# A change to a kernel

A Trainium2 kernel in raw Bass. Each change is traced through the code before it is run; then its result is given, and at the end why.

## The inputs

From the reference program:

~~~python
kernel_name = 'mk_recurrent_d2_jaxref_r8_6437e5'
~~~

The reference program's inputs, by name, type and shape:

~~~text
L0_attn_hidden_states: float32 [4, 1024, 256]
L0_attn_Wq: float32 [256, 256]
L0_attn_bq: float32 [256]
L0_attn_Wk: float32 [128, 256]
L0_attn_bk: float32 [128]
L0_attn_Wv: float32 [128, 256]
L0_attn_bv: float32 [128]
L0_attn_Wo: float32 [256, 256]
L0_attn_bo: float32 [256]
L0_attn_rand_matrix: float32 [8, 16]
L0_ffn_wg: float32 [8, 256]
L0_ffn_w1: float32 [8, 256, 352]
L0_ffn_w2: float32 [8, 176, 256]
L1_attn_Wq: float32 [256, 256]
L1_attn_bq: float32 [256]
L1_attn_Wk: float32 [256, 256]
L1_attn_bk: float32 [256]
L1_attn_Wv: float32 [256, 256]
L1_attn_bv: float32 [256]
L1_attn_Wo: float32 [256, 256]
L1_attn_bo: float32 [256]
L1_ffn_gate_w: float32 [16, 256]
L1_ffn_expert_gate_up: float32 [16, 352, 256]
L1_ffn_expert_down: float32 [16, 256, 176]
L1_ffn_shared_gate_up: float32 [1408, 256]
L1_ffn_shared_down: float32 [256, 704]
L1_ffn_shared_gate_vec: float32 [1, 256]
~~~

## The kernel

This version passes the check below. Parts that the changes do not touch are left out, as marked.

~~~python
from contextlib import ExitStack, contextmanager
import concourse.bass as bass
from concourse import mybir
F32 = mybir.dt.float32
F32R = mybir.dt.float32r
BF16 = mybir.dt.bfloat16
ALU = mybir.AluOpType
ACT = mybir.ActivationFunctionType
AX = mybir.AxisListType
P = 128
BATCH, SEQ, HID = 4, 1024, 256
TOKENS = BATCH * SEQ
TILES = TOKENS // P
# ... lines 14 to 20 left out
SHARE = -2.0 * (HEADS // KV_HEADS) / D
# ... lines 22 to 28 left out
E0, TOP0 = 8, 2
E1, TOP1 = 16, 4
# ... lines 31 to 35 left out
WE = KT * WU + 2 * HID
WT = 2 * KT * P + HID
# ... lines 38 to 43 stand in the diff
QK_TILES = 2 * HID // P
# ... lines 45 to 47 left out
SPAN = SEQ // CHUNK
@contextmanager
def phase(nc, shared=None):
# ... lines 51 to 59 left out
    def __init__(self):
        super().__init__()
        self.numbers = []
    def clear(self, nc):
        numbers = sorted(self.numbers)
        first = 0
# ... lines 66 to 69 left out
def new_semaphore(nc, ctx, name):
    handle = ctx.enter_context(nc.semaphore(name))
    ctx.numbers.append(handle.num)
    return handle
class Steps:
    def __init__(self, eng, sem):
        self.eng, self.sem, self.n, self.base = eng, sem, 0, 0
    def link(self, ins):
        self.n += 1
        ins.then_inc(self.sem, 1)
        self.eng.wait_ge(self.sem, self.base + self.n)
def three_passes(pe, out, w_hi, w_lo, x_hi, x_lo, kt, first=True, last=True, check=False):
# ... lines 82 to 96 left out
def split_weights(nc, tag, pairs, loads, scale=(), shared=None):
# ... lines 98 to 103 left out
        def _(sp):
            for dst, src in loads:
                sp.dma_start(dst, src).then_inc(w_in, 16)
        @block.vector
        def _(dve):
            dve.wait_ge(w_in, 16 * len(loads))
            for dst, src, factor in scale:
                dve.tensor_scalar(dst, src, factor, None, ALU.mult).then_inc(scaled, 1)
            if scale:
                dve.wait_ge(scaled, len(scale))
            for raw, hi, lo in pairs:
                dve.tensor_copy(hi, raw).then_inc(hi_done, 1)
            for n, (raw, hi, lo) in enumerate(pairs):
                dve.wait_ge(hi_done, n + 1)
                dve.tensor_tensor(lo, raw, hi.bitcast(F32), ALU.subtract).then_inc(lo_done, 1)
            if pairs:
                dve.wait_ge(lo_done, len(pairs))
def in_steps(eng, *stages, tiles=TILES, first=None, beside=None):
    most = max(lag for lag, _ in stages)
    first = first or POS_TILES
# ... lines 124 to 143 left out
def spans(arena, *shapes):
    first = 0
    for shape in shapes:
        n = 1
        for d in shape:
            n *= d
        names = " ".join("abc"[:len(shape)])
        yield arena[:, first:first + n].rearrange(f"p ({names}) -> p {names}", **dict(zip("abc", shape)))
        first += n
# ... lines 153 to 159 stand in the diff
        def sem(name):
            return new_semaphore(nc, ctx, f"{tag}_{name}")
        self.E, self.TOP, self.guard, self.NT, self.OWNED = E, TOP, guard, NT, owned
        self.SOFT, self.CHOICE, self.CUM, self.PLACE = 4, 7, 6, 7 + 2 * TOP
# ... lines 164 to 176 stand in the diff
        self.steps, self.shifted, self.soft_done, self.cum_done, self.prefix_done, self.prefix_out, self.rank_done, self.slots_done = (
            sem(x) for x in ("steps", "shifted", "soft_done", "cum_done", "prefix_done", "prefix_out", "rank_done", "slots_done"))
# ... lines 179 to 189 left out
        T, E, TOP = TILES, self.E, self.TOP
        r = Steps(dve, self.steps)
        logits, left, used, cum, same, rank, wts = self.logits, self.left, self.used, self.cum, self.same, self.rank, self.wts
        top, one, total, need, whole, more, ends, base = (self.top, self.one, self.total, self.need, self.whole, self.more, self.ends,
                                                          self.base)
# ... lines 195 to 296 left out
def scatter(pool, routing, rows, xs_dram, sent, m):
    (t, k), i = divmod(m, routing.TOP), m % len(sent)
    if m == 0:
        pool.wait_ge(routing.slots_done, 1)
# ... lines 301 to 307 stand in the diff
    BESIDE, RING = 3 * POS_TILES, 18
    QUADS, PAIRS = TILES // GROUP, TILES // PAIR
    with phase(nc) as (ctx, block):
        def sem(name):
            return new_semaphore(nc, ctx, f"fa_{name}")
        def sb(name, shape, dt=F32):
            return ctx.enter_context(nc.sbuf_tensor(f"fa_{name}", shape, dt))
        def ps(name, shape, n):
            return [ctx.enter_context(nc.psum_tensor(f"fa_{name}{i}", shape, F32)) for i in range(n)]
# ... lines 317 to 324 left out
        ones = sb("ones", [2, P], F32R)
# ... lines 326 to 332 stand in the diff
         v_out, bias_part, rot_parts, rot_done, sq_done, n2_done, norm_done, norm_part, inv_done, rotT_done, rotT_out, p_done, p_out,
         turns_part, turns_done, apart_done, sine_done, sines_done, A_done, centred, weighed_done, sums_done, out_done, ones_done) = (
            sem(x) for x in (
# ... lines 336 to 339 left out
        x_in = [sem(f"x_in{g}") for g in range(QUADS)]
        w_in, ident_in, bias_in, trig_in, rblk_in, sums_in, ids_in = (sem(x) for x in (
# ... lines 342 to 348 stand in the diff
        assert routing.PREFIX - 1 > 17 and routing.PIECES > 31
# ... lines 350 to 357 left out
        def _(sp):
            def fill(g):
                sp.dma_start(x_sb[:, GROUP * g:GROUP * (g + 1), :],
                             x_v[GROUP * g:GROUP * (g + 1)].rearrange("t p n -> p t n")).then_inc(x_in[g], 16)
# ... lines 362 to 368 stand in the diff
                        empty(0, t)
            def empty_late(t, i, b):
                empty(1, t)
            def store(t, i, b):
                seq = sp.snap(b) if not isinstance(b, int) else b
                sp.wait_ge(out_done, t + 1)
                sp.dma_start(o_dram[bass.ds(seq, 1), :, i * P:(i + 1) * P, :].rearrange("b h s d -> s (b h) d"),
                             out[:, i % 2, :].rearrange("p (h d) -> p h d", d=D)).then_inc(stored[i % 2], 16)
            for g in range(QUADS):
                fill(g)
# ... lines 379 to 385 stand in the diff
            for i in range(2):
                sp.wait_ge(stored[i], 8 * TILES)
        @block.vector
        def _(dve):
# ... lines 390 to 397 left out
            def inverse_root(g):
                some = mean_rstd[:, GROUP * g:GROUP * (g + 1), 1]
                dve.wait_ge(root_done, g + 1)
                dve.reciprocal(some, some).then_inc(rstd_done, 1)
# ... lines 402 to 408 stand in the diff
                two = slots(q)
                dve.tensor_tensor(XT_lo[:, two, :], psT[q % 2][:, :].rearrange("p (t n) -> p t n", t=PAIR), XT_hi[:, two, :].bitcast(F32),
                                  ALU.subtract).then_inc(lo_done, 1)
# ... lines 412 to 465 left out
            def beside(n):
# ... lines 467 to 472 left out
                if n < QUADS:
# ... lines 474 to 480 stand in the diff
            dve.wait_ge(bias_in, 16)
            s = Steps(dve, bias_part)
# ... lines 483 to 566 left out
        def _(pool):
            def rotate(t, i, b):
# ... lines 569 to 574 left out
                for half in range(2):
                    sin_i = sin[:, i, half * RF:half * RF + RF].unsqueeze(1).broadcast_to([P, QK_HEADS, RF])
                    other = (1 - half) * RF
                    pool.tensor_tensor(b3[:, :, half * RF:half * RF + RF], q3[:, :, other:other + RF], sin_i, ALU.mult)\
                        .then_inc(rot_parts, 1)
# ... lines 580 to 586 stand in the diff
                if 0 <= n - 2 < TILES:
# ... lines 588 to 595 left out
        def _(pe):
# ... lines 597 to 600 left out
            def transpose(q):
                pe.wait_ge(xn_done, PAIR * (q + 1))
                if q >= 2:
                    pe.wait_ge(lo_done, q - 1)
                for t in range(PAIR * q, PAIR * (q + 1)):
                    for k in range(KT):
                        at = (t - PAIR * q) * HID + k * P
                        ins = pe.transpose(psT[q % 2][:, at:at + P], rows[:, t, k * P:(k + 1) * P], ident[:])
                ins.then_inc(xT_done, 1)
# ... lines 610 to 651 left out
            for n in range(TILES + 12):
                if 0 <= n - 1 < PAIRS:
                    transpose(n - 1)
                if n == PREFIXED:
                    pe.wait_ge(sums_in, 32)
                    pe.wait_ge(lo_done, PAIRS)
                    routing.sum_prefixes(pe, psT[0], before, every)
# ... lines 659 to 665 stand in the diff
                        stage(n - lag, (n - lag) % POS_TILES, (n - lag) // POS_TILES)
class Buffers:
    RAW, SB, XR, YR = 2, 4, 4, 4
    def __init__(self, nc, ctx, tag, arena, OB, OT):
        self.OB = OB
        self.raw, self.wo, self.bo, self.o_st, self.oT, self.s_sb, self.xs, self.ys = spans(
            arena, (self.RAW, WE), (KT, HID), (HID,), (OB, HID), (OT, HID), (self.SB, HID), (self.XR, HID), (self.YR, HID))
        self.wo_in, self.bo_in = new_semaphore(nc, ctx, f"{tag}_wo_in"), new_semaphore(nc, ctx, f"{tag}_bo_in")
        self.raw_in = [new_semaphore(nc, ctx, f"{tag}_raw_in{i}") for i in range(self.RAW)]
        self.staged = [new_semaphore(nc, ctx, f"{tag}_staged{i}") for i in range(OB)]
    def load(self, sp, o_tile, wo_dram, bo_dram, w_dram):
        for t in range(self.OB):
            src = o_tile(t)
            sp.dma_start(self.o_st[:, t, :].rearrange("p (g n) -> p g n", g=src.shape[1]), src).then_inc(self.staged[t], 16)
        sp.dma_start(self.wo, wo_dram).then_inc(self.wo_in, 16)
        for i in range(self.RAW):
            sp.dma_start(self.raw[:, i, :], w_dram[i]).then_inc(self.raw_in[i], 16)
        sp.dma_start(self.bo, bo_dram.partition_broadcast(P)).then_inc(self.bo_in, 16)
class Early(Buffers):
    WB = 3
    def __init__(self, nc, ctx, arena):
        super().__init__(nc, ctx, "early", arena, 2, TILES // E1)
        self.X, = spans(arena, (2, KT, CHUNK))
        self.w_raw, = spans(arena[:, self.RAW * WE:], (MIDS, WT))
# ... lines 690 to 696 stand in the diff
    FIRST = POS_TILES * -(-(E + 2) // POS_TILES)
    def projected(n):
        return range(PAIR * n, PAIR * (n + 1)) if 0 <= n < E else ()
    with phase(nc) as (ctx, block):
        def sem(name):
            return new_semaphore(nc, ctx, f"{tag}_{name}")
        def sb(name, shape, dt=F32):
            return ctx.enter_context(nc.sbuf_tensor(f"{tag}_{name}", shape, dt))
# ... lines 705 to 710 left out
        xs, ys, raw, wo, bo = bufs.xs, bufs.ys, bufs.raw, bufs.wo, bufs.bo
        o_st, oT, s_sb = bufs.o_st, bufs.oT, bufs.s_sb
# ... lines 713 to 722 left out
        place_T, place_Y = ({x: k for k, x in enumerate(turns)} for turns in (turns_T, turns_Y))
        assert all(place[k, t] % 2 == t % 2 for place in (place_T, place_Y) for k, t in place if k == "x")
        (xT_done, xhi_done, xlo_done, up_done, silu_done, h_done, hT_done, hhi_done, hlo_done, down_done, y_out) = (
# ... lines 726 to 745 stand in the diff
                    for i in range(SB):
# ... lines 747 to 753 left out
                for t in projected(n):
# ... lines 755 to 757 left out
                    src = o_tile(t)
# ... lines 759 to 767 stand in the diff
            def load_owner(t, i, b):
# ... lines 769 to 790 left out
            def transpose(t, i, b):
                pe.wait_ge(x_in[i % XR], (t - i % XR) * 4 + 16)
                free(turns_T, place_T["x", t], xlo_done, oT_out)
                for k in range(KT):
                    ins = pe.transpose(psT[i % 2][:, k * P:(k + 1) * P], xs[:, i % XR, k * P:(k + 1) * P], ident[:])
                ins.then_inc(xT_done, 1)
# ... lines 797 to 881 left out
        def _(dve):
# ... lines 883 to 895 left out
            def h_low(t, i, b):
# ... lines 897 to 899 left out
                dve.tensor_tensor(h_lo[:, i % 2, :], psH[i % 2][:, 0:P], h_hi[:, i % 2, 0:P].bitcast(F32), ALU.subtract)
# ... lines 901 to 907 stand in the diff
                        dve.wait_ge(kept[t % SB], t // SB * 16)
                    dst = s_sb[:, t % SB, :] if s_keep is None else s_keep[:, t, :]
                    dve.scalar_tensor_tensor(dst, psY[place_Y["o", t] % 2][:, 0:HID], scale, bo, ALU.mult, ALU.add).then_inc(s_out, 1)
                if n < E:
                    dve.wait_ge(hiw_done, n + 1)
                    dve.tensor_tensor(w_lo[:, n, :], raw[:, n % RAW, :], w_hi[:, n, :].bitcast(F32), ALU.subtract).then_inc(low_done, 1)
            dve.memset(h[:, :, P:2 * P], 0.0).then_inc(h_blank, 1)
# ... lines 915 to 924 stand in the diff
    assert BUFS == TPC == QK_TILES and R == BUFS
    NV = HID + RW1
    with phase(nc, shared) as (ctx, block):
        def sem(name):
            return new_semaphore(nc, ctx, f"gp_{name}")
        def sb(name, shape, dt=F32):
            return ctx.enter_context(nc.sbuf_tensor(f"gp_{name}", shape, dt))
        def ps(name, shape, n):
            return [ctx.enter_context(nc.psum_tensor(f"gp_{name}{i}", shape, F32)) for i in range(n)]
# ... lines 934 to 939 left out
        count, aggr_step = tile_statistics(nc, ctx, "ln1", x_sb, mean_rstd)
# ... lines 941 to 949 left out
        def steps(*stages):
            for n in range(TILES + max(lag for lag, _ in stages)):
                for lag, stage in stages:
                    if lag <= n < TILES + lag:
                        stage(n - lag)
        def columns(XT, t, k=slice(None)):
            return XT[:, k, t // TPC % RING, t % TPC * P:t % TPC * P + P]
        @block.gpsimd
# ... lines 958 to 971 stand in the diff
                dve.wait_ge(first_done, t + 1)
                a = c[:, t % BUFS, :]
                dve.scalar_tensor_tensor(a, y[:, t % R, 1, :], wts[:, t, 1:2], a, ALU.mult, ALU.add).then_inc(comb_done, 1)
# ... lines 975 to 1003 left out
            def qk_low_half(k):
# ... lines 1005 to 1008 left out
                dve.scalar_tensor_tensor(qk_lo[:, m, :], psK[m][:], bias_qk[:, m:m + 1], qk_hi[:, m, :].bitcast(F32),
                                         ALU.add, ALU.subtract).then_inc(qklo_out, 1)
            dve.wait_ge(pads_done, BUFS)
            steps((5, inverse_root), (BASE, normalise), (BASE + 1, low_half), (1, combine), (BASE + 2, values), (3, residual),
                  (BASE + QK_LAG + 1, qk_low_half))
# ... lines 1014 to 1020 stand in the diff
            def gate(t):
                act.wait_ge(comb_done, t + 1)
# ... lines 1023 to 1050 left out
        def _(pe):
            def transpose(t):
                pe.wait_ge(xn_done, t + 1)
                if t >= 2:
                    pe.wait_ge(lo_done, t - 1)
                for k in range(KT):
                    ins = pe.transpose(psT[t % 2][:, k * P:(k + 1) * P], x_sb[:, t, k * P:(k + 1) * P], ident[:])
                ins.then_inc(xT_done, 1)
# ... lines 1059 to 1072 left out
                             lambda j: XT_lo[:, j, g % RING, :], KT).then_inc(qk_done, 1)
# ... lines 1074 to 1079 stand in the diff
            def save(t):
# ... lines 1081 to 1087 left out
            def store_qk(k):
                (g, m), b = divmod(k, QK_TILES), k // POS_TILES
                side, rows = m // KT, slice(m % KT * P, m % KT * P + P)
                first = g % SPAN * CHUNK
                sp.wait_ge(qklo_out, k + 1)
# ... lines 1093 to 1099 stand in the diff
                sp.wait_ge(saved[i], 16 * len(range(i, CHUNKS, RING)))
# ... lines 1101 to 1107 stand in the diff
            return new_semaphore(nc, ctx, f"{tag}_{name}")
        def sb(name, shape, dt=F32):
            return ctx.enter_context(nc.sbuf_tensor(f"{tag}_{name}", shape, dt))
        R, raw, X = len(got), early.w_raw, early.X
        w_hi, w_lo = sb("w_hi", [P, NM, WT], F32R), sb("w_lo", [P, NM, WT], F32R)
# ... lines 1113 to 1121 left out
        g_in, stored = ([[sem(f"{n}{i}_{q}") for q in range(TPC)] for i in range(2)] for n in ("g_in", "stored"))
# ... lines 1123 to 1129 left out
        def _(sp):
# ... lines 1131 to 1135 left out
            def residual(t):
                g, q = divmod(t, TPC)
                if g >= 2:
# ... lines 1139 to 1150 stand in the diff
                for t in range(g * TPC, (g + 1) * TPC):
# ... lines 1152 to 1168 stand in the diff
                act.wait_ge(w_in[w], 16)
                act.activation(w_hi[:, w, :], raw[:, w, :], ACT.Copy).then_inc(hiw_done, 1)
# ... lines 1171 to 1181 left out
            def high(g, j):
                n, b = g * NM + j, (g * NM + j) % 2
                act.wait_ge(h_done, n + 1)
                if n >= 2:
# ... lines 1186 to 1192 stand in the diff
            def gate(t):
                act.wait_ge(comb_done, t + 1)
# ... lines 1195 to 1305 left out
def causal_attention(nc, qk_dram, v_dram, ident, mask_qk, ident_b, m_dram, ao_dram, logits, before, every, tile_ids, pos, wts, te,
                     sig, rows, xs_dram, sent, early, o_tile, wo_dram, bo_dram, w_dram):
    SLOTS, PTS, LAG = 3, 3, 2
    with phase(nc) as (ctx, block):
        def sem(name):
            return new_semaphore(nc, ctx, f"ca_{name}")
        def sb(name, shape, dt=F32):
            return ctx.enter_context(nc.sbuf_tensor(f"ca_{name}", shape, dt))
# ... lines 1314 to 1316 left out
        PT = sb("PT", [P, PTS, GH, CHUNK])
# ... lines 1318 to 1321 left out
        steps = [(c, kt, max(kt * P - c * CHUNK, 0)) for c in range(SPAN) for kt in range((c + 1) * TPC)]
        NS = len(steps)
        cut_steps = [s for s, (c, kt, _) in enumerate(steps) if kt * P >= c * CHUNK]
        WHOLE, FIRST = 7, NU * 7 // 16
# ... lines 1326 to 1336 left out
        waited = sb("waited", [1, PTS + 1])
# ... lines 1338 to 1347 left out
        stack_in = [sem(f"stack_in{i}") for i in range(SLOTS)]
# ... lines 1349 to 1360 stand in the diff
            at = n * NS + s + FRONT
            return at if at < PIECES else None
        @block.gpsimd
        def _(pool):
            pool.memset(QS[:, 0, :, :].bitcast(F32), 0.0).then_inc(zeros_done, 1)
# ... lines 1366 to 1423 left out
        def _(pool):
# ... lines 1425 to 1427 left out
            for slot in range(1, SLOTS):
                for stack in (QS, KS):
# ... lines 1430 to 1444 stand in the diff
                cuts(n)
            for s in sent:
                pool.wait_ge(s, 16 * TILES * TOP1 // len(sent))
# ... lines 1448 to 1629 left out
def build(nc, a, out):
    x_v = a["x"].rearrange("(t p) n -> t p n", p=P)
    out_v = out.rearrange("b (t p) n -> (b t) p n", p=P)
    def dram(name, shape):
        return nc.dram_tensor(name, shape, F32, kind="Internal").ap()
    s1_dram = dram("s1_scratch", [TILES, P, HID])
# ... lines 1636 to 1638 left out
    m_dram = dram("m_scratch", [2, GH * POS_TILES, P])
# ... lines 1640 to 1647 stand in the diff
    with Scope() as top:
        top.callback(top.clear, nc)
        def sb(ctx, name, shape, dt=F32):
            return ctx.enter_context(nc.sbuf_tensor(name, shape, dt))
        ident = sb(top, "ident", [P, P])
        pos = [sb(top, f"pos{n}", [P, TILES, k], mybir.dt.uint32) for n, k in enumerate((TOP0, TOP1))]
# ... lines 1654 to 1661 stand in the diff
            return ap.rearrange("(a n) -> a n", a=1)
        with ExitStack() as held:
            mean_rstd = sb(held, "mean_rstd", [P, TILES, 2])
            logits = sb(held, "logits", [P, TILES, RW1])
            before, every = sb(held, "before", [P, P]), sb(held, "every", [P, P])
# ... lines 1667 to 1678 stand in the diff
                def o_tile0(t):
                    return o_rows[t // POS_TILES, t % POS_TILES]
                with Scope() as c2:
                    c2.callback(c2.clear, nc)
                    w_hi, w_lo = sb(c2, "ffn0_hi", [P, E0, WE], F32R), sb(c2, "ffn0_lo", [P, E0, WE], F32R)
# ... lines 1684 to 1690 stand in the diff
                wqk = [sb(first, f"wqk1_{half}", [P, KT, 2 * HID], F32R) for half in ("hi", "lo")]
                wvr = [sb(first, f"wvr1_{half}", [P, KT, HID + RW1], F32R) for half in ("hi", "lo")]
                b_raw, bias_qk, bias_v = (sb(first, "b_raw", [P, QK_TILES]), sb(first, "bias_qk", [P, QK_TILES]),
                                          sb(first, "bias_v", [P, HID]))
                with phase(nc) as middle:
                    split_weights(nc, "w1", [(w_raw[:, :, 0:2 * HID], wqk[0][:], wqk[1][:]),
                                             (w_raw[:, :, 2 * HID:], wvr[0][:], wvr[1][:])],
                                  [(w_raw[:], a["wqkvr1"]), (b_raw[:], a["bias_qk1"]),
# ... lines 1699 to 1710 stand in the diff
            def load_shared(sp):
                for g in range(2):
                    for k in range(KT):
# ... lines 1714 to 1722 stand in the diff
        done = new_semaphore(nc, ctx, "mk_done")
        @block.gpsimd
        def _(pool):
            for m in (ident_b, mask_qk):
                pool.memset(m[:, :], 0.0).then_inc(filled, 1)
            pool.wait_ge(filled, 2)
            pool.affine_select(out=ident_b[:, :], in_=ident_b[:, :], compare_op=ALU.not_equal, fill=1.0, base=0,
                               pattern=[[-1, P]], channel_multiplier=1).then_inc(done, 1)
            diagonal = mask_qk[:, P:2 * P]
            pool.affine_select(out=diagonal, in_=diagonal, compare_op=ALU.is_ge, fill=NEG, base=0,
                               pattern=[[-1, P]], channel_multiplier=1).then_inc(done, 1)
            pool.wait_ge(done, 2)
    return done
def kernel(**inputs):
# ... lines 1737 to 1746 left out
        for first in (0, P // 2):
# ... lines 1748 to 1763 left out
    rblk = np.zeros((P, P // D, RF), np.float32)
# ... lines 1765 to 1769 left out
    a["cos"] = np.concatenate([np.cos(angle), np.cos(angle)], -1).astype(np.float32)
# ... lines 1771 to 1776 stand in the diff
    a["shared1"] = in_tiles(sgu[:SHARED].T, sgu[SHARED:].T, w["L1_ffn_shared_down"].T)
# ... lines 1778 to 1790 left out
~~~

## The check

Each version is built for the chip and then run in the instruction-level simulator with its race detector on. The run must end, and the outputs must be finite and agree with the reference within bounds. A version can fail by a data race, a semaphore race, a deadlock, NaN or inf, wrong values, a read of memory that it has not written, or a refusal by the build. The simulator fills memory that was never written with NaN and refuses most reads of bytes that still belong to an earlier tile.

## Change 1, to the kernel above

~~~diff
--- before.py
+++ after.py
@@ -38,6 +38,9 @@
 W0 = HID + 2 * KV_HEADS * D + E0
 SLOTS0, SLOTS1 = TOKENS * TOP0 // P + E0 - 1, TOKENS * TOP1 // P + E1 - 1
 EMPTY = [-(-s // TILES) for s in (SLOTS0, SLOTS1)]
+TOPS = (TOP0, TOP1)
+WIDE = [HID + 2 * k for k in TOPS]
+BATCH_OF_TILES = 16
 GH = 4
 GROUPS = HEADS // GH
 STRIP, VW = 32, D + 1
@@ -153,7 +156,7 @@
 def tile_of(ap, t):
     return ap[:, bass.ds(t, 1), :].rearrange("p a n -> p (a n)")
 class Routing:
-    def __init__(self, nc, ctx, tag, logits, E, TOP, guard, NT, owned, tile_ids, pos, wts, te):
+    def __init__(self, nc, ctx, tag, logits, E, TOP, guard, NT, owned, tile_ids, extra, pos, wts, te, room=None):
         T = TILES
         def sb(name, shape, dt=F32):
             return ctx.enter_context(nc.sbuf_tensor(f"{tag}_{name}", shape, dt))
@@ -164,13 +167,16 @@
         self.PREFIX = self.SOFT + TOP * self.CHOICE + self.CUM + 1
         self.PIECES = self.PREFIX - 1 + self.PLACE + owned
         self.logits, self.tile_ids, self.pos, self.wts, self.te = logits, tile_ids, pos, wts, te
-        self.left, self.used, self.cum = (sb(x, [P, T, E]) for x in ("left", "used", "cum"))
+        if room is None:
+            self.left, self.used, self.cum = (sb(x, [P, T, E])[:, :, :] for x in ("left", "used", "cum"))
+        else:
+            self.left, self.used, self.cum = spans(room, (T, E), (T, E), (T, E))
         self.same = [sb(f"same{k}", [P, T, E]) for k in range(TOP)]
         self.rank = sb("rank", [P, E])
         self.top, self.one, self.total = sb("top", [P, T]), sb("one", [P, T]), sb("total", [P, T])
         self.need, self.whole, self.more, self.ends, self.base = (sb(x, [P, E]) for x in ("need", "whole", "more", "ends", "base"))
         self.prefix = sb("prefix", [P, 2 * E])
-        self.pos_f = sb("pos_f", [P, T, TOP])
+        self.pos_f = extra[:, :, 0:TOP]
         self.owner_f = sb("owner_f", [1, NT])
         self.owner = self.used[0:1, :, :].rearrange("p t e -> p (t e)")
         assert -(-NT // owned) * E <= T * E
@@ -301,7 +307,7 @@
     if m >= len(sent):
         pool.wait_ge(sent[i], m // len(sent) * 16)
     pool.indirect_dma_start(xs_dram, bass.IndirectOffsetOnAxis(routing.pos[:, t, k:k + 1], 0), rows[:, t, :], None).then_inc(sent[i], 16)
-def first_attention(nc, a, x_v, x_sb, rows, mean_rstd, xs_dram, logits, w_raw, w_all, bias, cos, sin, rblk, ident,
+def first_attention(nc, a, x_v, x_sb, rows, later, mean_rstd, xs_dram, logits, w_raw, w_all, bias, cos, sin, rblk, ident,
                     before, every, tile_ids, o_dram, pos, wts, te, sent):
     NQ, NQK, NV = HEADS * D, QK_HEADS * D, KV_HEADS * D
     BATCHED, GROUP, PAIR = 4, 4, 2
@@ -326,7 +332,7 @@
         b_hi, b_lo, b_two = sb("b_hi", [2, W0], F32R), sb("b_lo", [2, W0]), sb("b_two", [2, W0], F32R)
         A = sb("A", [P, 2, HEADS, KV_HEADS])
         out = sb("out", [P, 2, NQ])
-        blank = sb("blank", [P, HID])
+        blank = sb("blank", [P, max(WIDE)])
         psT, psO = ps("psT", [P, CHUNK], 2), ps("psO", [P, CHUNK], 2)
         psQ, psV, psR, psP = (ps(x, [P, CHUNK], 1)[0] for x in ("psQ", "psV", "psR", "psP"))
         (eps_done, root_done, rstd_done, xn_done, xT_done, hi_done, lo_done, logits_out, whi_done, wlo_done, qk_done, qk_out, v_done,
@@ -342,7 +348,8 @@
             "w_in", "ident_in", "bias_in", "trig_in", "rblk_in", "sums_in", "ids_in"))
         emptied, stored = [sem("emptied0"), sem("emptied1")], [sem("stored0"), sem("stored1")]
         count, aggr_step = tile_statistics(nc, ctx, "ln0", x_sb, mean_rstd)
-        routing = Routing(nc, ctx, "r0", logits, E0, TOP0, 1e-20, SLOTS0, 3, tile_ids, pos, wts, te)
+        routing = Routing(nc, ctx, "r0", logits, E0, TOP0, 1e-20, SLOTS0, 3, tile_ids, rows[:, :, HID:], pos, wts, te,
+                          w_raw[:, :, :].rearrange("p k n -> p (k n)"))
         ROUTED = {18: range(0, 9), 19: range(9, 17), 20: range(17, routing.PREFIX - 1), 22: range(routing.PREFIX - 1, 31),
                   23: range(31, routing.PIECES)}
         PREFIXED, SENT = 21, BESIDE
@@ -362,7 +369,7 @@
             def empty(layer, t):
                 wide = EMPTY[layer]
                 sp.dma_start(xs_dram[layer].rearrange("(p t) n -> p t n", p=P)[:, bass.ds(t * wide, wide), :],
-                             blank[:, :].unsqueeze(1).broadcast_to([P, wide, HID])).then_inc(emptied[layer], 16)
+                             blank[:, 0:WIDE[layer]].unsqueeze(1).broadcast_to([P, wide, WIDE[layer]])).then_inc(emptied[layer], 16)
             def beside(n):
                 if 1 <= n <= 8:
                     for t in range(4 * (n - 1), 4 * n):
@@ -379,7 +386,9 @@
             sp.dma_start(before, a["before"]).then_inc(sums_in, 16)
             sp.dma_start(every, a["every"]).then_inc(sums_in, 16)
             sp.dma_start(tile_ids, a["tile_ids"].rearrange("(a n) -> a n", a=1)[:, 0:SLOTS1]).then_inc(ids_in, 16)
-            sp.wait_ge(ones_done, 2)
+            for layer, extra in enumerate((rows[:, :, HID + TOP0:], later[:, :, TOP1:])):
+                sp.dma_start(extra, a[f"goals{layer}"]).then_inc(ids_in, 16)
+            sp.wait_ge(ones_done, 3)
             in_steps(sp, (9, empty_late), (14, store), first=BESIDE, beside=beside)
             for layer in range(2):
                 sp.wait_ge(emptied[layer], 16 * TILES)
@@ -402,7 +411,7 @@
             def normalise(q):
                 dve.wait_ge(rstd_done, q * PAIR // GROUP + 1)
                 for t in range(PAIR * q, PAIR * (q + 1)):
-                    dve.tensor_scalar(rows[:, t, :], x_sb[:, t, :], mean_rstd[:, t, 0:1], mean_rstd[:, t, 1:2], ALU.subtract, ALU.mult)\
+                    dve.tensor_scalar(rows[:, t, 0:HID], x_sb[:, t, :], mean_rstd[:, t, 0:1], mean_rstd[:, t, 1:2], ALU.subtract, ALU.mult)\
                        .then_inc(xn_done, 1)
             def low_half(q):
                 dve.wait_ge(hi_done, q + 1)
@@ -474,7 +483,7 @@
                     statistics(n)
                 if n == min(ROUTED):
                     dve.wait_ge(logits_out, PAIRS)
-                    dve.wait_ge(ids_in, 16)
+                    dve.wait_ge(ids_in, 48)
                 for at in ROUTED.get(n, ()):
                     route(at)
             dve.wait_ge(ident_in, 16)
@@ -580,7 +589,8 @@
                 pool.wait_ge(rot_parts, t * 3 + 3)
                 pool.tensor_tensor(rot[:, i % 2, :], rot_a[:, i % 2, :], rot_b[:, i % 2, :], ALU.add).then_inc(rot_done, 1)
             pool.memset(ones[:].bitcast(F32), 1.0).then_inc(ones_done, 1)
-            pool.memset(blank[:, :], 0.0).then_inc(ones_done, 1)
+            pool.memset(blank[:, 0:HID], 0.0).then_inc(ones_done, 1)
+            pool.memset(blank[:, HID:], -1.0).then_inc(ones_done, 1)
             routing.ranks(pool)
             pool.wait_ge(trig_in, 32)
             for n in range(TILES + 2 * POS_TILES):
@@ -659,7 +669,7 @@
                 if n == 2:
                     pe.wait_ge(wlo_done, 1)
                     pe.wait_ge(bias_part, 4)
-                    pe.wait_ge(ones_done, 2)
+                    pe.wait_ge(ones_done, 3)
                     pe.wait_ge(rblk_in, 16)
                 for lag, stage in ((2, project), (3, transpose_rotated), (12, sum_groups), (4, random_projection)):
                     if lag <= n < TILES + lag:
@@ -690,7 +700,7 @@
         assert 2 * KT * CHUNK <= self.RAW * WE and self.WB * WT <= KT * HID + HID + self.OB * HID + 2 * HID + self.SB * HID
         self.xt_in = [[new_semaphore(nc, ctx, f"early_xt_in{i}_{k}") for k in range(KT)] for i in range(2)]
         self.w_in = [new_semaphore(nc, ctx, f"early_w_in{i}") for i in range(MIDS)]
-def project_beside_experts(nc, tag, o_tile, scale, s_keep, s_dram, w_dram, E, NT, te, w_hi, w_lo, xs_dram, ys_dram, ident, bufs,
+def project_beside_experts(nc, tag, o_tile, scale, s_keep, s_dram, w_dram, E, NT, TOP, te, slot_ids, w_hi, w_lo, xs_dram, y_dram, ident, bufs,
                            load_first=None, load_last=None):
     XR, YR, RAW, OB, SB = bufs.XR, bufs.YR, bufs.RAW, bufs.OB, bufs.SB
     LAG, PAIR = 2, TILES // E
@@ -726,20 +736,35 @@
             sem(x) for x in ("xT_done", "xhi_done", "xlo_done", "up_done", "silu_done", "h_done", "hT_done", "hhi_done", "hlo_done",
                              "down_done", "y_out"))
         x_in, stored = [sem(f"x_in{i}") for i in range(XR)], [sem(f"stored{i}") for i in range(YR)]
+        batches = [slice(t, min(t + BATCH_OF_TILES, NT)) for t in range(0, NT, BATCH_OF_TILES)]
+        assert len(batches) <= FIRST - 1
+        extra, ids, met = sb("extra", [P, NT, 2 * TOP]), sb("ids", [P, NT]), sb("met", [P, NT, TOP])
+        goal_f, aside, goal = sb("goal_f", [P, NT]), sb("aside", [P, NT]), sb("goal", [P, NT], mybir.dt.uint32)
+        ids_in, goal_part, goal_done = (sem(x) for x in ("ids_in", "goal_part", "goal_done"))
+        extra_in = [sem(f"extra_in{i}") for i in range(len(batches))]
+        @block.gpsimd
+        def _(pool):
+            for t in range(NT):
+                pool.wait_ge(goal_done, t // BATCH_OF_TILES + 1)
+                pool.wait_ge(y_out, t + 1)
+                pool.indirect_dma_start(y_dram, bass.IndirectOffsetOnAxis(goal[:, t:t + 1], 0), ys[:, t % YR, :], None)\
+                    .then_inc(stored[t % YR], 16)
+            for i in range(YR):
+                pool.wait_ge(stored[i], 16 * len(range(i, NT, YR)))
         @block.sync
         def _(sp):
             def load(t, i, b):
                 row = sp.snap(t) if not isinstance(t, int) else t
                 if late(t, XR):
                     sp.wait_ge(xT_done, t - (XR - 1))
-                sp.dma_start(xs[:, i % XR, :], xs_dram.rearrange("(t p) n -> t p n", p=P)[bass.ds(row, 1)]
+                sp.dma_start(xs[:, i % XR, :], xs_dram.rearrange("(t p) n -> t p n", p=P)[bass.ds(row, 1), :, 0:HID]
                              .rearrange("a p n -> p (a n)")).then_inc(x_in[i % XR], 16)
-            def store(t, i, b):
-                row = sp.snap(t) if not isinstance(t, int) else t
-                sp.wait_ge(y_out, t + 1)
-                sp.dma_start(ys_dram.rearrange("(t p) n -> t p n", p=P)[bass.ds(row, 1)].rearrange("a p n -> p (a n)"),
-                             ys[:, i % YR, :]).then_inc(stored[i % YR], 16)
             def beside(n):
+                if n == 0:
+                    sp.dma_start(ids[:, :], slot_ids[:, 0:NT]).then_inc(ids_in, 16)
+                if n < len(batches):
+                    sp.dma_start(extra[:, batches[n], :], xs_dram.rearrange("(t p) n -> p t n", p=P)[:, batches[n], HID:])\
+                      .then_inc(extra_in[n], 16)
                 if n == FIRST - 1 and load_last is not None:
                     sp.wait_ge(low_done, E)
                     sp.wait_ge(s_out, TILES)
@@ -759,9 +784,7 @@
                     sp.dma_start(o_st[:, t % OB, :].rearrange("p (g n) -> p g n", g=src.shape[1]), src).then_inc(staged[t % OB], 16)
             if load_first is not None:
                 load_first(sp)
-            in_steps(sp, (0, load), (LAG + XR + 1, store), tiles=NT, first=FIRST, beside=beside)
-            for i in range(YR):
-                sp.wait_ge(stored[i], 16 * len(range(i, NT, YR)))
+            in_steps(sp, (0, load), tiles=NT, first=FIRST, beside=beside)
         @block.tensor
         def _(pe):
             owners = {}
@@ -901,7 +924,22 @@
                 low = slice(P // 2, P)
                 dve.tensor_tensor(h_hi[low, i % 2, P:2 * P], psH[i % 2][low, P:2 * P], h_hi[low, i % 2, P:2 * P].bitcast(F32), ALU.subtract)\
                    .then_inc(hlo_done, 1)
+            def goals(k):
+                some, r = batches[k], Steps(dve, goal_part)
+                r.base = 5 * k
+                dve.wait_ge(extra_in[k], 16)
+                mine = ids[:, some].unsqueeze(2).broadcast_to([P, some.stop - some.start, TOP])
+                r.link(dve.tensor_tensor(met[:, some, :], extra[:, some, 0:TOP], mine, ALU.is_equal))
+                r.link(dve.tensor_tensor(met[:, some, :], met[:, some, :], extra[:, some, TOP:], ALU.mult))
+                r.link(dve.tensor_reduce(goal_f[:, some], met[:, some, :], AX.X, ALU.add))
+                r.link(dve.scalar_tensor_tensor(aside[:, some], goal_f[:, some], 0.0, ids[:, some], ALU.is_equal, ALU.mult))
+                r.link(dve.scalar_tensor_tensor(goal_f[:, some], goal_f[:, some], float(TOKENS * TOP), aside[:, some], ALU.add, ALU.add))
+                dve.tensor_copy(goal[:, some], goal_f[:, some]).then_inc(goal_done, 1)
             def beside(n):
+                if n == 1:
+                    dve.wait_ge(ids_in, 16)
+                if 0 <= n - 1 < len(batches):
+                    goals(n - 1)
                 for t in projected(n - 1):
                     dve.wait_ge(s_done, t + 1)
                     if s_keep is None and t >= SB:
@@ -915,10 +953,9 @@
             dve.wait_ge(h_blank, 1)
             dve.wait_ge(bo_in, 16)
             in_steps(dve, (LAG, x_low), (LAG + 1, gated), (LAG + 2, h_low), tiles=NT, first=FIRST, beside=beside)
-def gather(pool, y_dram, pos, dst, tile, TOP, got):
-    for k in range(TOP):
-        pool.indirect_dma_start(dst[:, k, :], None, y_dram, bass.IndirectOffsetOnAxis(pos[:, tile, k:k + 1], 0)).then_inc(got, 16)
-def gate_and_project(nc, y_dram, pos, wts, got, x_sb, s_sb, x1_dram, mean_rstd, logits, w_qk, w_vr, bias_qk, bias_v, ident,
+def chosen(y_dram, TOP):
+    return y_dram[0:TOKENS * TOP, :].rearrange("(t p k) n -> t p k n", p=P, k=TOP)
+def gate_and_project(nc, y_dram, wts, got, x_sb, s_sb, x1_dram, mean_rstd, logits, w_qk, w_vr, bias_qk, bias_v, ident,
                      qk_dram, v_dram, xt_dram, shared=None):
     BUFS, RING, KEPT = 4, 3, 8
     R, BASE, QK_LAG = len(got), 8, 5
@@ -958,14 +995,10 @@
         def _(pool):
             for b in range(BUFS):
                 pool.memset(v_st[:, b, :, D:VW], 1.0).then_inc(pads_done, 1)
-            def rows(t):
-                if t >= R:
-                    pool.wait_ge(comb_done, t - R + 1)
-                gather(pool, y_dram, pos, y[:, t % R, :, :], t, TOP0, got[t % R])
             def product(t):
                 pool.wait_ge(gate_done, t + 1)
                 pool.tensor_tensor(s_sb[:, t, :], s_sb[:, t, :], c[:, t % BUFS, :], ALU.mult).then_inc(mul_done, 1)
-            steps((0, rows), (2, product))
+            steps((2, product))
         @block.vector
         def _(dve):
             def combine(t):
@@ -1014,7 +1047,7 @@
         @block.scalar
         def _(act):
             def first(t):
-                act.wait_ge(got[t % R], 16 * TOP0 * (t // R + 1))
+                act.wait_ge(got[t % R], 16 * (t // R + 1))
                 if t >= BUFS:
                     act.wait_ge(mul_done, t - BUFS + 1)
                 act.activation(c[:, t % BUFS, :], y[:, t % R, 0, :], ACT.Copy, scale=wts[:, t, 0:1]).then_inc(first_done, 1)
@@ -1074,6 +1107,10 @@
             steps((BASE, transpose), (BASE + 1, values_and_logits), (BASE + QK_LAG, features))
         @block.sync
         def _(sp):
+            def rows(t):
+                if t >= R:
+                    sp.wait_ge(comb_done, t - R + 1)
+                sp.dma_start(y[:, t % R, :, :], chosen(y_dram, TOP0)[t]).then_inc(got[t % R], 16)
             def keep(t):
                 sp.wait_ge(sum_done, t + 1)
                 sp.dma_start(x1_dram[t], x_sb[:, t, :]).then_inc(x1_stored[t % KEPT], 16)
@@ -1093,7 +1130,7 @@
                 for half, st in enumerate((qk_hi, qk_lo)):
                     dst = qk_dram[half, side].rearrange("(b g) r n -> b (g r) n", g=GROUPS)[b, rows, first:first + CHUNK]
                     sp.dma_start(dst, st[:, m, :].bitcast(F32)).then_inc(qk_stored[m], 16)
-            steps((3, keep), (BASE + 2, save), (BASE + 2, store_v), (BASE + QK_LAG + 1, store_qk))
+            steps((0, rows), (3, keep), (BASE + 2, save), (BASE + 2, store_v), (BASE + QK_LAG + 1, store_qk))
             for i in range(KEPT):
                 sp.wait_ge(x1_stored[i], 16 * TILES // KEPT)
             for i in range(RING):
@@ -1101,7 +1138,7 @@
             for b in range(BUFS):
                 sp.wait_ge(v_stored[b], 16 * TILES // BUFS)
                 sp.wait_ge(qk_stored[b], 32 * TILES // BUFS)
-def shared_and_gate(nc, tag, w_dram, xt_dram, y_dram, pos, wts, got, sig, x_dram, s_dram, out_dram, early, shared=None):
+def shared_and_gate(nc, tag, w_dram, xt_dram, y_dram, wts, got, sig, x_dram, s_dram, out_dram, early, shared=None):
     NM = MIDS
     with phase(nc, shared) as (ctx, block):
         def sem(name):
@@ -1139,12 +1176,18 @@
                     sp.wait_ge(stored[g % 2][q], 16 * (g // 2))
                 for src, dst in ((x_dram, xt), (s_dram, stt)):
                     sp.dma_start(dst[:, g % 2, q, :], src[t]).then_inc(g_in[g % 2][q], 16)
+            def rows(t):
+                if t >= R:
+                    sp.wait_ge(part_done, (t - R + 1) * (TOP1 - 1))
+                sp.dma_start(y[:, t % R, :, :], chosen(y_dram, TOP1)[t]).then_inc(got[t % R], 16)
             def store(t):
                 g, q = divmod(t, TPC)
                 sp.wait_ge(sum_done, t + 1)
                 sp.dma_start(out_dram[t], xt[:, g % 2, q, :]).then_inc(stored[g % 2][q], 16)
             for w in range(early.WB, NM):
                 sp.dma_start(raw[:, w, :], w_dram[w]).then_inc(w_in[w], 16)
+            for t in range(R):
+                rows(t)
             for t in range(2 * TPC):
                 residual(t)
             for g in range(CHUNKS):
@@ -1152,17 +1195,13 @@
                     if g + 2 < CHUNKS and t % TPC == 0:
                         features(g + 2)
                     store(t)
+                    if t + R < TILES:
+                        rows(t + R)
                     if t >= 1 and t + 2 * TPC - 1 < TILES:
                         residual(t + 2 * TPC - 1)
             for i in range(2):
                 for q in range(TPC):
                     sp.wait_ge(stored[i][q], 16 * CHUNKS // 2)
-        @block.gpsimd
-        def _(pool):
-            for t in range(TILES):
-                if t >= R:
-                    pool.wait_ge(part_done, (t - R + 1) * (TOP1 - 1))
-                gather(pool, y_dram, pos, y[:, t % R, :, :], t, TOP1, got[t % R])
         @block.scalar
         def _(act):
             def weights(w):
@@ -1186,7 +1225,7 @@
                     act.wait_ge(down_done, n - 1)
                 act.activation(h_hi[:, b, :], h[:, b, :], ACT.Copy).then_inc(hi_done, 1)
             def first(t):
-                act.wait_ge(got[t % R], 16 * TOP1 * (t // R + 1))
+                act.wait_ge(got[t % R], 16 * (t // R + 1))
                 if t >= TPC:
                     act.wait_ge(mul_done, t - TPC + 1)
                 act.activation(c[:, t % TPC, :], y[:, t % R, 0, :], ACT.Copy, scale=wts[:, t, 0:1]).then_inc(first_done, 1)
@@ -1349,12 +1388,12 @@
         m_in = [sem(f"m_in{i}") for i in range(SLOTS)]
         ao_stored = [sem("ao_stored0"), sem("ao_stored1")]
         LOADS = 5
-        routing = Routing(nc, ctx, "r1", logits, E1, TOP1, 0.0, SLOTS1, 5, tile_ids, pos, wts, te)
+        routing = Routing(nc, ctx, "r1", logits, E1, TOP1, 0.0, SLOTS1, 5, tile_ids, rows[:, :, HID:], pos, wts, te)
         PIECES, PREFIX = routing.PIECES, routing.PREFIX
         FRONT = PREFIX % NS + NS - WHOLE + 1
         PREFIXED, PREFIX_STEP = divmod(PREFIX - FRONT - 1, NS)
         assert PREFIXED >= 1 and USE[1] < PREFIX_STEP < WHOLE - 1
-        FIRST_SENT, SENT = -(-(PIECES - FRONT) // NS) + 1, [1, 1, 1, 9, 1, 1, 1, 1]
+        FIRST_SENT, SENT = -(-(PIECES - FRONT) // NS) + 1, [1, 1, 2] * (NS // 3)
         assert FIRST_SENT + -(-TILES * TOP1 // sum(SENT)) <= ROUNDS
         gate_done, k_blank = sem("gate_done"), sem("k_blank")
         def piece_at(n, s):
@@ -1430,15 +1469,16 @@
                     pool.memset(stack[:, slot, :, :].bitcast(F32), 0.0).then_inc(zeros_done, 1)
             pool.wait_ge(filled, 2)
             def cuts(n):
-                for d, s in enumerate(cut_steps):
+                for s in range(NS):
                     off = steps[s][2]
                     pool.wait_ge(exp_done, n * (GH * NS) + GH * s + GH)
-                    diagonal = PT[:, s % PTS, :, off:off + P]
-                    pool.tensor_tensor(waited[:, s % PTS:s % PTS + 1], waited[:, PTS:], waited[:, PTS:], ALU.mult).then_inc(cut_done, 1)
-                    pool.affine_select(out=diagonal, in_=diagonal, compare_op=ALU.is_ge, fill=0.0, base=0,
-                                       pattern=[[0, GH], [1, P]], channel_multiplier=-1).then_inc(cut_done, 1)
-                    first = (n - FIRST_SENT) * sum(SENT) + sum(SENT[:d])
-                    for m in range(first, first + SENT[d]):
+                    if s in cut_steps:
+                        diagonal = PT[:, s % PTS, :, off:off + P]
+                        pool.tensor_tensor(waited[:, s % PTS:s % PTS + 1], waited[:, PTS:], waited[:, PTS:], ALU.mult).then_inc(cut_done, 1)
+                        pool.affine_select(out=diagonal, in_=diagonal, compare_op=ALU.is_ge, fill=0.0, base=0,
+                                           pattern=[[0, GH], [1, P]], channel_multiplier=-1).then_inc(cut_done, 1)
+                    first = (n - FIRST_SENT) * sum(SENT) + sum(SENT[:s])
+                    for m in range(first, first + SENT[s]):
                         if 0 <= m < TILES * TOP1:
                             scatter(pool, routing, rows, xs_dram, sent, m)
             for n in range(ROUNDS):
@@ -1640,8 +1680,8 @@
     ao_dram = dram("ao_scratch", [ROUNDS, POS_TILES, P, GH * D])
     x1_dram = dram("x1_scratch", [TILES, P, HID])
     xt_dram = dram("xt_scratch", [CHUNKS, P, KT, CHUNK])
-    xs_dram = [dram(f"xs{n}_scratch", [EMPTY[n] * TILES * P, HID]) for n in range(2)]
-    ys_dram = [dram(f"ys{n}_scratch", [s * P, HID]) for n, s in enumerate((SLOTS0, SLOTS1))]
+    xs_dram = [dram(f"xs{n}_scratch", [EMPTY[n] * TILES * P, WIDE[n]]) for n in range(2)]
+    ys_dram = [dram(f"ys{n}_scratch", [TOKENS * k + s * P, HID]) for n, (k, s) in enumerate(zip(TOPS, (SLOTS0, SLOTS1)))]
     ao_rows = ao_dram.rearrange("(b g) t p n -> b t p g n", g=GROUPS)
     def o_tile(t):
         return ao_rows[t // POS_TILES, t % POS_TILES]
@@ -1654,8 +1694,9 @@
         wts = [sb(top, f"wts{n}", [P, TILES, k]) for n, k in enumerate((TOP0, TOP1))]
         te = [sb(top, f"te{n}", [1, s], mybir.dt.int32) for n, s in enumerate((SLOTS0, SLOTS1))]
         sig = sb(top, "sig", [P, TILES])
-        x_sb = sb(top, "x_sb", [P, TILES, HID])
-        early = Early(nc, top, x_sb[:, :, :].rearrange("p t n -> p (t n)"))
+        x_rows = sb(top, "x_sb", [P, TILES, WIDE[1]])
+        x_sb = x_rows[:, :, 0:HID]
+        early = Early(nc, top, x_rows[:, :, :].rearrange("p t n -> p (t n)"))
         sent = [[new_semaphore(nc, top, f"sent{n}_{i}") for i in range(8)] for n in range(2)]
         got = [[new_semaphore(nc, top, f"got{n}_{i}") for i in range(4 + 4 * n)] for n in range(2)]
         def row(ap):
@@ -1667,12 +1708,12 @@
             tile_ids = sb(held, "tile_ids", [1, SLOTS1])
             with ExitStack() as first:
                 with ExitStack() as c3:
-                        xn = sb(c3, "xn0", [P, TILES, HID])
+                        xn = sb(c3, "xn0", [P, TILES, WIDE[0]])
                         w_raw = sb(c3, "wqkvr0_raw", [P, KT, W0])
                         w_all = [sb(c3, f"wqkvr0_{half}", [P, KT, W0], F32R) for half in ("hi", "lo")]
                         rblk, bias_raw = sb(c3, "rblk", [P, 64]), sb(c3, "bias0_raw", [2, W0])
                         cos, sin = sb(c3, "cos", [P, POS_TILES, D]), sb(c3, "sin", [P, POS_TILES, D])
-                        first_attention(nc, a, x_v, x_sb, xn, mean_rstd, xs_dram, logits[:, :, 0:E0], w_raw, w_all, bias_raw, cos, sin, rblk,
+                        first_attention(nc, a, x_v, x_sb, xn, x_rows[:, :, HID:], mean_rstd, xs_dram, logits[:, :, 0:E0], w_raw, w_all, bias_raw, cos, sin, rblk,
                                         ident, before[:], every[:], tile_ids[:, :], o_dram, pos[0], wts[0], te[0][:, :], sent[0])
                 s0 = sb(first, "s0", [P, TILES, HID])
                 o_rows = o_dram.rearrange("b h s d -> (b h s d)").rearrange("(b t p g n) -> b t p g n", b=BATCH, p=P, g=1, n=HID)
@@ -1684,7 +1725,7 @@
                     OB0, OT0 = 4, TILES // E0
                     room = sb(c2, "room0", [P, Buffers.RAW * WE + HID * (KT + 1 + OB0 + OT0 + Buffers.SB + Buffers.XR + Buffers.YR)])
                     bufs = Buffers(nc, c2, "late", room[:, :], OB0, OT0)
-                    project_beside_experts(nc, "f0", o_tile0, SHARE, s0, None, a["ffn0"], E0, SLOTS0, te[0], w_hi, w_lo, xs_dram[0],
+                    project_beside_experts(nc, "f0", o_tile0, SHARE, s0, None, a["ffn0"], E0, SLOTS0, TOP0, te[0], a["slot_ids"], w_hi, w_lo, xs_dram[0],
                                            ys_dram[0], ident, bufs, lambda sp: bufs.load(sp, o_tile0, a["wo0"], a["bo0"], a["ffn0"]))
                 W3 = 3 * HID
                 w_raw = sb(first, "wqkvr1_raw", [P, KT, W3 + RW1])
@@ -1699,12 +1740,12 @@
                                    (bias_v[:], a["bias_v1"].partition_broadcast(P))],
                                   scale=[(w_raw[:, :, 0:HID], w_raw[:, :, 0:HID], 0.25), (bias_qk[:, 0:KT], b_raw[:, 0:KT], 0.25),
                                          (bias_qk[:, KT:QK_TILES], b_raw[:, KT:QK_TILES], 1.0)], shared=middle)
-                    gate_and_project(nc, ys_dram[0], pos[0], wts[0], got[0], x_sb, s0, x1_dram, mean_rstd, logits, wqk, wvr, bias_qk,
+                    gate_and_project(nc, ys_dram[0], wts[0], got[0], x_sb, s0, x1_dram, mean_rstd, logits, wqk, wvr, bias_qk,
                                      bias_v, ident, qk_dram, v_dram, xt_dram, middle)
             with ExitStack() as c:
                 ident_b, mask_qk = sb(c, "ident_b", [P, P], BF16), sb(c, "mask_qk", [P, 2 * P], BF16)
                 causal_attention(nc, qk_dram, v_dram, ident, mask_qk, ident_b, m_dram, ao_dram, logits, before[:], every[:],
-                                 tile_ids[:, 0:SLOTS1], pos[1], wts[1], te[1][:, :], sig[:, :], x_sb, xs_dram[1], sent[1], early,
+                                 tile_ids[:, 0:SLOTS1], pos[1], wts[1], te[1][:, :], sig[:, :], x_rows, xs_dram[1], sent[1], early,
                                  o_tile, a["wo1"], a["bo1"], a["ffn1"])
         with ExitStack() as c:
             w_hi, w_lo = sb(c, "ffn1_hi", [P, E1, WE], F32R), sb(c, "ffn1_lo", [P, E1, WE], F32R)
@@ -1714,9 +1755,9 @@
                         sp.dma_start(early.X[:, g, k, :], xt_dram[g, :, k]).then_inc(early.xt_in[g][k], 16)
                 for w in range(early.WB):
                     sp.dma_start(early.w_raw[:, w, :], a["shared1"][w]).then_inc(early.w_in[w], 16)
-            project_beside_experts(nc, "f1", o_tile, 1.0, None, s1_dram, a["ffn1"], E1, SLOTS1, te[1], w_hi, w_lo, xs_dram[1], ys_dram[1],
+            project_beside_experts(nc, "f1", o_tile, 1.0, None, s1_dram, a["ffn1"], E1, SLOTS1, TOP1, te[1], a["slot_ids"], w_hi, w_lo, xs_dram[1], ys_dram[1],
                                    ident, early, load_last=load_shared)
-        shared_and_gate(nc, "g1", a["shared1"], xt_dram, ys_dram[1], pos[1], wts[1], got[1], sig, x1_dram, s1_dram, out_v, early)
+        shared_and_gate(nc, "g1", a["shared1"], xt_dram, ys_dram[1], wts[1], got[1], sig, x1_dram, s1_dram, out_v, early)
 def masks(nc, ident_b, mask_qk, shared=None):
     with phase(nc, shared) as (ctx, block):
         filled = new_semaphore(nc, ctx, "mk_filled")
@@ -1771,6 +1812,9 @@
     a["sin"] = np.concatenate([-np.sin(angle), np.sin(angle)], -1).astype(np.float32)
     a["before"], a["every"] = np.triu(np.ones((P, P), np.float32), 1), np.ones((P, P), np.float32)
     a["tile_ids"] = np.arange(SLOTS1, dtype=np.float32)
+    a["slot_ids"] = np.arange(SLOTS1 * P, dtype=np.float32).reshape(SLOTS1, P).T
+    for layer, k in enumerate(TOPS):
+        a[f"goals{layer}"] = (np.arange(TOKENS * k, dtype=np.float32) - TOKENS * k).reshape(TILES, P, k).transpose(1, 0, 2)
     a["ffn0"] = per_expert(w["L0_ffn_w1"], w["L0_ffn_w2"])
     a["ffn1"] = per_expert(w["L1_ffn_expert_gate_up"].transpose(0, 2, 1), w["L1_ffn_expert_down"].transpose(0, 2, 1))
     sgu = w["L1_ffn_shared_gate_up"]
~~~

### Trace

1. The hunks in order.
 - Constants: TOPS=(2,4), WIDE=[260,264], batches of 16 tiles.
 - Routing: `left/used/cum` may live in `room`; `pos_f` becomes `extra[:, :, 0:TOP]`.
 - first_attention: `blank` is 264 wide; `Routing` gets `rows[:, :, HID:]` and the flattened `w_raw`; the empty DMAs widen; two goals DMAs go on `ids_in`; `ones_done` goes 2 to 3, `ids_in` 16 to 48; the -1.0 memset is added.
 - project_beside_experts: new `extra, ids, met, goal_f, aside, goal`; semaphores `ids_in, goal_part, goal_done, extra_in`; a pool block scatters `ys`; the sync `store` goes; DVE gains `goals(k)`.
 - gate_and_project and shared_and_gate: gathers on pool become plain sync DMAs, and `got` counts 16 per tile.
 - causal_attention: `SENT` has 12 entries and `cuts` visits all steps.
 - build: DRAM widths, `x_rows`, call arguments. kernel: `slot_ids`, `goals0/1`.

2. Index arithmetic. `goals` holds (t·128+p)·k+j − TOKENS·k at [p,t,j]. `chosen` reads row (t·128+p)·k+j through "(t p k) n". They agree. Layer 1: token 5, choice 2 gives 22−16384. On the slot where `extra[..0:4]` equals the id, the product is −16362; adding 16384 gives 22. The largest goal is −1, so a taken slot never sums to 0. An empty slot holds −1.0 in all its carried columns: no id matches, the sum is ±0, `is_equal` 0.0 gives 1, `aside` is the id, and the goal is 16384+id. The largest is 16384+143·128−1=34687, inside `TOKENS * k + s * P`=34688 rows. All are below 2^24, so fp32 is exact. Goals are distinct, so no scatter repeats a row.

3. Are the carried columns written before scatter? Layer 0: row columns 256:258 are `pos_f` and 258:260 come from `goals0`. Layer 1: 256:260 `pos_f`, 260:264 `goals1`, loaded in the first phase. Filling and normalising touch only 0:HID. DVE waits `ids_in` 48 = 16·3 before routing, and pool waits `slots_done`. The three DMAs share one semaphore but only the full sum is waited for, which is sound by the Trainium skill's DMA page on increments of 16. Between phases `x_sb` is a 0:HID view, so gate_and_project leaves 260:264 alone.

4. `blank`: pool increments `ones_done` three times (ones, zeros, −1). Sync and PE both wait for 3, sync before using it. Layer 0 sends columns 0:260, i.e. 256 zeros and four −1. Both memsets are therefore complete.

5. `left/used/cum` over `w_raw`: 3·32·8=768 columns against 2·W0=2·(264+2·KV_HEADS·D). This needs KV_HEADS·D at least 60; the values are left out. Can the weights still be read? PE waits `wlo_done` at n=2, and the first routing piece is at n=18 on DVE behind `logits_out`=PAIRS, which needs projections that used the split weights. The high-half readers finished before that, and `left` comes later on DVE, behind its wait on `logits_out`.

6. `goals(k)` on DVE. Batches: NT=71 gives 5 (last 64:71), NT=143 gives 9 (last 128:143). FIRST−1 is 15 and 23 with eight tiles per position, so the assertion holds. k=0: links wait 1..5; k=1: base 5, waits 6..10; k=8: 41..45. Every dependent read has a completed link before it, which is required as DVE order alone does not protect a read after write. `tensor_copy` to uint32 follows the fifth link. Operands are SBUF fp32; the reduce is [P,16,TOP] to [P,16] along X. `ids_in` is waited at n=1, before goals(0).

7. Does sync supply `extra_in` in time? DVE step n needs batch n−1, issued in sync's step n−1. Sync's load t waits transposes through t−4, which need DVE steps through at most t−2, hence at most batch t−3. That chain goes strictly backward. The body of `in_steps` with a largest lag of 0 is left out.

8. Pool scatter: tile 0 waits `goal_done` 1 and `y_out` 1; tile 16 `goal_done` 2; tile 142 `goal_done` 9 and `y_out` 143. `stored[t % 4]` increases by 16 per tile, as the removed store did, so unseen reuse waits keep their numbers. The final wait for i=0, NT=143 is 16·36. The removed sync waits are thus restated on pool, and the phase ends only after the rows land.

9. Reading `xs`: `[bass.ds(row, 1), :, 0:HID]` merges a size-1 axis, so the stride of 260 or 264 does no harm. The extra DMA, [128,16,4] or [128,16,8], stays inside EMPTY·32=96 or 160 tiles. Its data was scattered or emptied in an earlier phase.

10. gate_and_project: rows(t) waits `comb_done` t−3. `combine` waits `first_done`, so both y halves have been read. `got[t%4]`: t=0→16, t=4→32, t=31→128; one DMA per slot is in flight. Could sync block itself? At step n it needs combine(n−4) at DVE step n−3, preceded by normalise(n−11), whose x1 store is in sync step n−8; value stores needed are n−18 or earlier, issued by step n−8. It goes backward too.

11. shared_and_gate: rows 0..7 are issued before the residuals. After store(t), which waits `sum_done` t+1, rows(t+8) waits `part_done` 3(t+1). That is implied by the sum. t=23 issues the last, 31; `got[7]` reaches 64 for t=31. `features(g+2)` before store(4g): y tiles through 4g+7 are already issued, while residuals reach about the same distance. The unseen order on ACT cannot be followed further; the gates already depended on these residuals.

12. causal: SPAN=2 gives 4+8=12 steps; cuts are s=0..3 and 8..11. `[1,1,2]*4` sums to 16 as before, so the `FIRST_SENT` assertion is unchanged. First trip: s=0 sends m=0, s=1 m=1, s=2 m=2,3; s=11 ends at 15; eight rounds send 128. Exponential waits rise by 4 per step. `cut_done` increments stay on cut steps only. Extra waits at s=4..7 are for exponentials whose cuts precede them in pool order.

13. Early arena: 32·264=8448 columns, offsets unchanged. Its loads now overlap differently placed tiles; the wait guarding `load` is left out, though the total sends per semaphore are the same.

14. Space: first_attention adds 1024+512+32 bytes and drops 3072+256. f1 adds 143·(32+4+16+12)=9152 bytes plus 1024 for `x_rows`. The total cannot be formed. Twelve new semaphores in a phase are modest against the 256 on the core, of which some are reserved.

15. Weighing: no fault follows from printed lines. The riskiest new access is the pool scatter of `ys` by `goal`; `pool.wait_ge(goal_done, t // BATCH_OF_TILES + 1)` with the `y_out` wait closes it, and the final `stored` waits close the later reads. What remains is the unseen size of `w_raw`, the f1 space and the body of `in_steps`. The forecast is that the version should pass.

Verdict before the run: it passes the check (chance of passing: 80 in 100).

### Result

The version failed with a semaphore race.

~~~text
SemaphoreRace: Pool (I-10062) drains, which waits for semaphore $247  to reach 272, the software DGE's count for the DMAs it queued on it, but the semaphore is at 0 after being decremented or cleared by Pool (I-10053) without a dma_reset: on hardware Pool is still waiting (dma_reset the semaphore before clearing it).
~~~

## Trying a fix

The message says that Pool drains and needs $247 at 272, the software DGE's count, after Pool's I-10053 returned it to 0 without `dma_reset`. 272 is 16·17: in `f0`, NT is 71 and `stored[3]` takes tiles 3, 7, to 67, 17 scatters; $247 is therefore likely `stored[3]`. The change moved this store from sync to `pool.indirect_dma_start`, but left `stored` in the phase's scope, whose semaphores are likely cleared at its end. The final `wait_ge` proves the rows landed, and does not reset the queue's count. `f1` has the same slip, at 576 and 560. The repair here keeps these counts alive from zero, as `sent` is kept in `top`. The freed `got` places pay for them: four stay for `gp`, and `g1`, now fed by sync, takes eight local ones.

~~~diff
--- before.py
+++ after.py
@@ -701,5 +701,5 @@
         self.xt_in = [[new_semaphore(nc, ctx, f"early_xt_in{i}_{k}") for k in range(KT)] for i in range(2)]
         self.w_in = [new_semaphore(nc, ctx, f"early_w_in{i}") for i in range(MIDS)]
-def project_beside_experts(nc, tag, o_tile, scale, s_keep, s_dram, w_dram, E, NT, TOP, te, slot_ids, w_hi, w_lo, xs_dram, y_dram, ident, bufs,
+def project_beside_experts(nc, tag, o_tile, scale, s_keep, s_dram, w_dram, E, NT, TOP, te, slot_ids, w_hi, w_lo, xs_dram, y_dram, ident, bufs, stored,
                            load_first=None, load_last=None):
     XR, YR, RAW, OB, SB = bufs.XR, bufs.YR, bufs.RAW, bufs.OB, bufs.SB
@@ -736,5 +736,6 @@
             sem(x) for x in ("xT_done", "xhi_done", "xlo_done", "up_done", "silu_done", "h_done", "hT_done", "hhi_done", "hlo_done",
                              "down_done", "y_out"))
-        x_in, stored = [sem(f"x_in{i}") for i in range(XR)], [sem(f"stored{i}") for i in range(YR)]
+        x_in = [sem(f"x_in{i}") for i in range(XR)]
+        assert len(stored) == YR
         batches = [slice(t, min(t + BATCH_OF_TILES, NT)) for t in range(0, NT, BATCH_OF_TILES)]
         assert len(batches) <= FIRST - 1
@@ -1139,5 +1140,5 @@
                 sp.wait_ge(v_stored[b], 16 * TILES // BUFS)
                 sp.wait_ge(qk_stored[b], 32 * TILES // BUFS)
-def shared_and_gate(nc, tag, w_dram, xt_dram, y_dram, wts, got, sig, x_dram, s_dram, out_dram, early, shared=None):
+def shared_and_gate(nc, tag, w_dram, xt_dram, y_dram, wts, sig, x_dram, s_dram, out_dram, early, shared=None):
     NM = MIDS
     with phase(nc, shared) as (ctx, block):
@@ -1146,4 +1147,5 @@
         def sb(name, shape, dt=F32):
             return ctx.enter_context(nc.sbuf_tensor(f"{tag}_{name}", shape, dt))
+        got = [sem(f"got{i}") for i in range(8)]
         R, raw, X = len(got), early.w_raw, early.X
         w_hi, w_lo = sb("w_hi", [P, NM, WT], F32R), sb("w_lo", [P, NM, WT], F32R)
@@ -1699,5 +1701,6 @@
         early = Early(nc, top, x_rows[:, :, :].rearrange("p t n -> p (t n)"))
         sent = [[new_semaphore(nc, top, f"sent{n}_{i}") for i in range(8)] for n in range(2)]
-        got = [[new_semaphore(nc, top, f"got{n}_{i}") for i in range(4 + 4 * n)] for n in range(2)]
+        got = [new_semaphore(nc, top, f"got{i}") for i in range(4)]
+        put = [[new_semaphore(nc, top, f"put{n}_{i}") for i in range(Buffers.YR)] for n in range(2)]
         def row(ap):
             return ap.rearrange("(a n) -> a n", a=1)
@@ -1727,5 +1730,5 @@
                     bufs = Buffers(nc, c2, "late", room[:, :], OB0, OT0)
                     project_beside_experts(nc, "f0", o_tile0, SHARE, s0, None, a["ffn0"], E0, SLOTS0, TOP0, te[0], a["slot_ids"], w_hi, w_lo, xs_dram[0],
-                                           ys_dram[0], ident, bufs, lambda sp: bufs.load(sp, o_tile0, a["wo0"], a["bo0"], a["ffn0"]))
+                                           ys_dram[0], ident, bufs, put[0], lambda sp: bufs.load(sp, o_tile0, a["wo0"], a["bo0"], a["ffn0"]))
                 W3 = 3 * HID
                 w_raw = sb(first, "wqkvr1_raw", [P, KT, W3 + RW1])
@@ -1741,5 +1744,5 @@
                                   scale=[(w_raw[:, :, 0:HID], w_raw[:, :, 0:HID], 0.25), (bias_qk[:, 0:KT], b_raw[:, 0:KT], 0.25),
                                          (bias_qk[:, KT:QK_TILES], b_raw[:, KT:QK_TILES], 1.0)], shared=middle)
-                    gate_and_project(nc, ys_dram[0], wts[0], got[0], x_sb, s0, x1_dram, mean_rstd, logits, wqk, wvr, bias_qk,
+                    gate_and_project(nc, ys_dram[0], wts[0], got, x_sb, s0, x1_dram, mean_rstd, logits, wqk, wvr, bias_qk,
                                      bias_v, ident, qk_dram, v_dram, xt_dram, middle)
             with ExitStack() as c:
@@ -1757,6 +1760,6 @@
                     sp.dma_start(early.w_raw[:, w, :], a["shared1"][w]).then_inc(early.w_in[w], 16)
             project_beside_experts(nc, "f1", o_tile, 1.0, None, s1_dram, a["ffn1"], E1, SLOTS1, TOP1, te[1], a["slot_ids"], w_hi, w_lo, xs_dram[1], ys_dram[1],
-                                   ident, early, load_last=load_shared)
-        shared_and_gate(nc, "g1", a["shared1"], xt_dram, ys_dram[1], wts[1], got[1], sig, x1_dram, s1_dram, out_v, early)
+                                   ident, early, put[1], load_last=load_shared)
+        shared_and_gate(nc, "g1", a["shared1"], xt_dram, ys_dram[1], wts[1], sig, x1_dram, s1_dram, out_v, early)
 def masks(nc, ident_b, mask_qk, shared=None):
     with phase(nc, shared) as (ctx, block):
~~~

Separate `put` semaphores start at zero for each layer, so the left-out waits on `stored` keep their counts, and later drains find the full totals. `top` still holds twelve in place of the old `got`; `f0` and `f1` hold four fewer and `g1` eight more, whose fit is likely. The end of `top` already clears `sent`. A second fault in later phases may have been hidden, mainly in the arena or the reordered loads. Chance of passing: 77 in 100.

The patched version passed the check.

The run confirms that phase-local `stored` was the fault; the patched version was not run on a chip. The patch cures it and keeps Pool's scatters and sync's reads, and gives up no overlap. That the phase's end clears its semaphores, that `g1` has room for eight more, and that the end of `top` clears `sent`, were guesses at left-out lines. Moving `got` to pay for `put` answers no message. No other printed place needs mending.

## Why change 1 failed

The deciding rule comes from the message: the software DGE keeps a count for the DMAs queued on a semaphore, and a later Pool drain waits for that count. Before the change sync's DMAs incremented `stored`, so no such count was tied to it and the phase could clear it.

The kernel's own waits had been met, so no data is lost at that point. The message says Pool would still wait on hardware: a hang, not run.

The patched version lets no phase's clear fall between the scatters and later drains. No `dma_reset` appears in the printed lines; `top.callback(top.clear, nc)` registers the clear for when `top` closes, and part of `clear` is left out.

The trace in hindsight. Step 8 went wrong. It noted that "`stored[t % 4]` increases by 16 per tile, as the removed store did" and that the waits are "restated on pool", and took a semaphore moved from sync's DMAs to Pool's as equivalent. It never asked who clears the semaphore afterwards, or whether a software-generated DMA leaves state tied to it. Step 14 only counted the new semaphores. Step 15 picked the pool scatter as the riskiest access, but called it closed by its waits and left the clearing of `stored` off its list of what remains.

The printed code held the hint. The printed pool-issued DMAs of the passing kernel use `sent` and `got`, both made with `new_semaphore(nc, top, ...)`, while most sync-issued ones use phase-local names (those of `early` are made with `top` too). `Scope.clear` and `ctx.numbers` suggest that scope decides when a number is cleared.

Step 12 is also worded loosely: steps 4 to 7 have no cuts of their own, so the added waits there are only for exponentials; the cuts that precede them in Pool's order are those of steps 0 to 3. The 9152 bytes, the 34688 rows and the nine batches hold on recount.

To carry over. When a change moves a DMA from sync to Pool, check where its semaphore is created and cleared: by this checker's message, one that the software DGE has counted must not be cleared without a `dma_reset` while a later Pool drain still waits for that count.
